# A change to a kernel

A Trainium2 kernel in raw Bass. Each change is traced through the code before it is run; then its result is given, and at the end why.

## The inputs

The reference program's inputs, by name, type and shape:

~~~text
x: float32 [16, 112, 256]
ctx_1024: float32 [16, 375, 256]
L0_attn_wq: float32 [256, 64]
L0_attn_bq: float32 [64]
L0_attn_wk: float32 [256, 64]
L0_attn_bk: float32 [64]
L0_attn_wv: float32 [256, 64]
L0_attn_bv: float32 [64]
L0_attn_wo: float32 [64, 256]
L0_attn_bo: float32 [256]
L0_xattn_Wqkv: float32 [256, 768]
L0_xattn_bqkv: float32 [768]
L0_xattn_Wqkv_aux: float32 [256, 768]
L0_xattn_bqkv_aux: float32 [768]
L0_xattn_Wo: float32 [256, 256]
L0_xattn_bo: float32 [256]
L0_xattn_g: float32 [16]
L0_ffn_W_exp: float32 [256, 1024]
L0_ffn_b_exp: float32 [1024]
L0_ffn_up_weights: float32 [10, 512, 2, 2]
L0_ffn_up_bias: float32 [1024]
L0_ffn_down_weights: float32 [10, 512, 2, 2]
L0_ffn_W_con: float32 [1024, 256]
L0_ffn_b_con: float32 [256]
L0_ffn_down_bias: float32 [256]
L1_attn_qkv_w: float32 [768, 256]
L1_attn_out_w: float32 [256, 256]
L1_xattn_W_q: float32 [256, 256]
L1_xattn_W_kv: float32 [256, 512]
L1_ffn_w_gate: float32 [704, 256]
L1_ffn_w_up: float32 [704, 256]
L1_ffn_w_down: float32 [256, 704]
~~~

## The kernel

This version passes the check below. Parts that the changes do not touch are left out, as marked.

~~~python
from contextlib import ExitStack
import concourse.bass as bass
from concourse import mybir
F32 = mybir.dt.float32
BF16 = mybir.dt.bfloat16
I32 = mybir.dt.int32
ACT = mybir.ActivationFunctionType
ALU = mybir.AluOpType
AX = mybir.AxisListType
B, T, D = 16, 112, 256
TC, KT = 375, 125
NK = TC // KT
KD = D // 128
G = 4
NG = B // G
H, HD = 16, 16
HS = 64
HID = 1024
NHT = HID // 128
FF = 704
BLK = 16
LN_EPS = 1e-5
RMS_EPS = 1e-6
MIDS = (0.25, 0.75, 1.25, 1.75, 2.5, 3.5, 5.0)
FINAL = {1: ("a_x", NG), 2: ("x_x", B), 3: ("f_x", B), 4: ("r_x", B), 5: ("c_x", B), 6: ("m_x", B)}
NORMS = {"a": 0, "x": NG, "f": NG + B, "r": 2 * NG + B, "c": 2 * NG + 2 * B, "m": 2 * NG + 3 * B}
TURNS = {"a": 0, "x": NG, "r": NG + B, "c": NG + 2 * B}
CROSS = {"x": 0, "c": B}
HEADS = {"x": 0, "r": B, "c": 2 * B}
class Sems:
    def __init__(self, nc, ctx):
        self.nc, self.ctx, self.made = nc, ctx, {}
    def __call__(self, name):
        if name not in self.made:
            self.made[name] = self.ctx.enter_context(self.nc.semaphore(name))
        return self.made[name]
def bcast(ap, dim, n):
    shape = list(ap.shape)
    shape.insert(dim, n)
    return ap.unsqueeze(dim).broadcast_to(shape)
def build(nc, a, c, out, parts=6):
    with ExitStack() as ctx:
        def sb(name, shape, dt=F32):
            return ctx.enter_context(nc.sbuf_tensor(name, shape, dt))
        def ps(name, shape, dt=F32):
            return ctx.enter_context(nc.psum_tensor(name, shape, dt))
        s = Sems(nc, ctx)
        PS = ps("PS", [128, 4, 512])
        PT = ps("PT", [128, 2, 512])
        PO = ps("PO", [128, 2, 512])
        X = sb("X", [T, B, D])
        ident = sb("ident", [128, 128])
        identb = sb("identb", [T, T], BF16)
        causal = sb("causal", [T, T])
        causal4 = sb("causal4", [T, 4, T], BF16)
        headmask = sb("headmask", [128, 8])
        headsum = sb("headsum", [128, 128])
        cosq = sb("cosq", [128, T])
# ... lines 59 to 85 left out
        c_wv = sb("c_wv", [128, KD, D])
        m_wgu = sb("m_wgu", [128, KD, 2, FF])
        m_wd = sb("m_wd", [128, 6, D])
        m_rs = sb("m_rs", [128, 64])
        stats = sb("stats", [T, G, 6])
        meanvar = sb("meanvar", [T, G, 2])
        logvar = sb("logvar", [T, G])
        rstd = sb("rstd", [T, G])
        xn = sb("xn", [T, G, D])
        xnT = sb("xnT", [128, KD, G * T])
        tick_v = sb("tick_v", [1, 1])
        tick_g = sb("tick_g", [1, 3])
# ... lines 98 to 113 left out
        xnall = sb("xnall", [128, B, D])
        big = sb("big", [128, 8704])
        def ln_vector(v, n, src, w, nb, dst=None):
            for j in range(nb):
                last = v.bn_stats(stats[:, j, :], src(j))
# ... lines 119 to 129 left out
        def ln_scalar(act, n, w, nb):
            act.wait_ge(s("ln_meanvar"), w + NORMS[n])
            act.activation(logvar[:, 0:nb], meanvar[:, 0:nb, 1], ACT.Ln,
                           bias=eps_ln[0:T, :]).then_inc(s("ln_logvar"), 1)
            act.wait_ge(s("ln_logvar"), w + NORMS[n])
            act.activation(rstd[:, 0:nb], logvar[:, 0:nb], ACT.Exp,
                           scale=-0.5).then_inc(s("ln_rstd"), 1)
        def ln_tensor(pe, n, w, nb, src=xn):
            pe.wait_ge(s("ln_xn"), w + NORMS[n])
            for k in range(KD):
                for j in range(nb):
                    last = pe.transpose(PS[:, k, j * T:(j + 1) * T], src[:, j, k * 128:(k + 1) * 128],
                                        ident[0:T, 0:T])
            last.then_inc(s("ln_tr"), 1)
        def ln_copy(act, n, w, nb):
            act.wait_ge(s("ln_tr"), w + TURNS[n])
            act.activation(xnT[:, :, 0:nb * T], PS[:, 0:KD, 0:nb * T], ACT.Copy).then_inc(s("ln_xnT"), 1)
        def take_wait(gp):
            gp.tensor_tensor(tick_g[:, 0:1], tick_g[:, 1:2], tick_g[:, 2:3], ALU.add)
        def p1_vector(v):
            with v.Fori(0, NG, 1) as g:
# ... lines 151 to 154 left out
                v.tensor_scalar(kT[0:HS, 0, 0:G * T], PS[0:HS, 3, 0:G * T], a_bqk[:, 1:2], None,
                                ALU.add).then_inc(s("a_k"), 1)
                v.tensor_tensor(p1v, PO[0:T, 0, 0:G * HS].rearrange("p (j h) -> p j h", j=G),
                                bcast(a_bv[:], 1, G), ALU.add).then_inc(s("a_v"), 1)
                v.wait_ge(s("a_scores"), w)
                v.scalar_tensor_tensor(out=p1s, in0=PT[0:T, 0, 0:G * T].rearrange("p (j k) -> p j k", j=G),
                                       scalar=HS ** -0.5, in1=bcast(causal[:], 1, G),
                                       op0=ALU.mult, op1=ALU.add).then_inc(s("a_masked"), 1)
                v.wait_ge(s("a_masked"), w)
                v.tensor_reduce(negmax[:, 0:G, 0], p1s, AX.X, ALU.max, negate=True).then_inc(s("a_max"), 1)
# ... lines 165 to 169 left out
                for j in range(G):
                    last = v.scalar_tensor_tensor(out=Xg[:, g, j, :], in0=PS[0:T, j // 2, (j % 2) * D:(j % 2 + 1) * D],
                                                  scalar=rden[:, 0, j:j + 1], in1=Xg[:, g, j, :],
                                                  op0=ALU.mult, op1=ALU.add)
                last.then_inc(s("a_x"), 1)
        def p1_gpsimd(gp):
            with gp.Fori(0, NG, 1) as g:
                gp.wait_ge(s("ln_xn"), g + 1 + NORMS["a"])
                take_wait(gp)
                gp.tensor_tensor(Xg[:, g, :, :], Xg[:, g, :, :], bcast(a_bo[:], 1, G),
                                 ALU.add).then_inc(s("a_xb"), 1)
        def p1_scalar(act):
            with act.Fori(0, NG, 1) as g:
# ... lines 183 to 193 left out
                act.wait_ge(s("a_ptr"), w)
                act.activation(p1pT, PT[0:T, 1, 0:G * T], ACT.Copy).then_inc(s("a_pT"), 1)
                act.wait_ge(s("a_z"), w)
                act.activation(p1z, PO[0:HS, 1, 0:G * T], ACT.Copy).then_inc(s("a_zT"), 1)
        def p1_tensor(pe):
            with pe.Fori(0, NG, 1) as g:
# ... lines 200 to 232 left out
        NP = H // 2
        ctx_tiles = a["ctx_1024"].rearrange("b (k p) d -> b p k d", p=KT)
        def ctx_load(sp, n, count):
            with sp.Fori(0, count, 1) as b:
                sp.wait_ge(s("ctx_tr"), b + 1 + CROSS[n])
                sp.dma_start(ctxn[:], ctx_tiles[b + 1]).then_inc(s("ctx"), 16)
        def ctx_tensor(pe, n, b):
            pe.wait_ge(s("ctx"), b * 16 + 16 * (CROSS[n] + 1))
            for k in range(KD):
                for t in range(NK):
                    last = pe.transpose(PS[:, 2 + k, t * KT:(t + 1) * KT], ctxn[:, t, k * 128:(k + 1) * 128],
                                        ident[0:KT, 0:KT])
            last.then_inc(s("ctx_tr"), 1)
        def queries_gpsimd(gp, n, b):
            gp.wait_ge(s("queries"), b + 1 + HEADS[n])
            for m in range(KD):
                last = gp.tensor_tensor(qm[:, m * 8:(m + 1) * 8, :], bcast(qT[:, m, 0:T], 1, 8),
                                        bcast(headmask[:], 2, T), ALU.mult)
            last.then_inc(s("queries_by_head"), 1)
        def project_tensor(pe, n, b, wo, n_o):
            pe.wait_ge(s(n + "_o"), b * n_o + n_o)
            for k in range(KD):
                last = pe.transpose(PT[:, 0, k * T:(k + 1) * T],
                                    o_main[:].rearrange("p h e -> p (h e)")[:, k * 128:(k + 1) * 128], ident[0:T, 0:T])
            last.then_inc(s("heads_otr"), 1)
            pe.wait_ge(s("heads_oT"), b + 1 + HEADS[n])
            for k in range(KD):
                last = pe.matmul(PO[0:T, 0, 0:D], oT[:, k, :], wo[:, k, :], start=k == 0, stop=k == KD - 1)
            last.then_inc(s("heads_out"), 1)
        def project_scalar(act, n, b):
            act.wait_ge(s("heads_otr"), b + 1 + HEADS[n])
            act.activation(oT[:].rearrange("p k t -> p (k t)"), PT[:, 0, 0:KD * T], ACT.Copy).then_inc(s("heads_oT"), 1)
        def residual_vector(v, n, b):
            v.wait_ge(s("heads_out"), b + 1 + HEADS[n])
            v.tensor_tensor(X[:, b, :], PO[0:T, 0, 0:D], X[:, b, :], ALU.add).then_inc(s(n + "_x"), 1)
        def p2_tensor(pe):
            def scores(b, i):
                for e in range(2):
                    h = 2 * i + e
                    last = pe.matmul(PS[0:T, 2 * (i % 2) + e, 0:T + TC], qm[:, h, :], kT[:, h // 8, :],
                                     start=True, stop=True)
                last.then_inc(s("x_scores"), 1)
            def weigh(b, i):
                pe.wait_ge(s("x_pTs"), b * NP + (i + 1))
                pe.wait_ge(s("x_pTv"), b * NP + (i + 1))
                for e in range(2):
                    h = 2 * i + e
                    pe.matmul(PO[0:T, 0, h * HD:(h + 1) * HD], probT[0:T, e, NK, :], vv[0:T, NK, h, 0:HD],
                              start=True, stop=True)
                    for t in range(NK):
                        last = pe.matmul(PO[0:T, 1, h * HD:(h + 1) * HD], probT[:, e, t, :], vv[:, t, h, 0:HD],
                                         start=t == 0, stop=t == NK - 1)
                last.then_inc(s("x_pv"), 1)
# ... lines 286 to 355 left out
        def p2_vector(v):
            with v.Fori(0, B, 1) as b:
# ... lines 358 to 362 left out
                v.tensor_scalar(kT[:, 1, 0:T], PS[:, 1, 0:T], x_bqk[:, 1, 1:2], None, ALU.add)
                v.tensor_scalar(kT[:, 1, T:T + TC], PS[:, 1, T:T + TC], x_bka[:, 1:2], None, ALU.add).then_inc(s("x_kT"), 1)
                v.wait_ge(s("x_vp"), w)
                v.tensor_tensor(vv[0:T, NK, :, 0:HD], PO[0:T, 0, 0:D].rearrange("p (h e) -> p h e", h=H),
# ... lines 367 to 372 left out
                def maxima(i):
                    v.wait_ge(s("x_scores"), b * NP + (i + 1))
                    for part, (lo, hi) in enumerate(((0, T), (T, T + TC))):
                        last = v.tensor_reduce(negmax[:, 2 * i:2 * i + 2, part],
                                               PS[0:T, 2 * (i % 2):2 * (i % 2) + 2, lo:hi], AX.X, ALU.max, negate=True)
                    last.then_inc(s("x_max"), 1)
                maxima(0)
                for i in range(NP):
# ... lines 381 to 385 left out
                    v.tensor_copy(probT[:, 1, :, :].rearrange("p t q -> p (t q)"),
                                  PT[0:KT, 1, 0:(NK + 1) * T]).then_inc(s("x_pTv"), 1)
                v.wait_ge(s("x_probs"), b * NP + NP)
                v.reciprocal(rden[:], sums[:]).then_inc(s("x_o"), 1)
                v.wait_ge(s("x_o"), b * 4 + 1)
                v.tensor_tensor(rden[:], rden[:], x_gate[:], ALU.mult).then_inc(s("x_o"), 1)
                v.wait_ge(s("x_o"), b * 4 + 2)
                v.wait_ge(s("x_pv"), b * NP + NP)
                v.tensor_tensor(o_main[:], PO[0:T, 0, 0:D].rearrange("p (h e) -> p h e", h=H),
                                bcast(rden[:, 0, :], 2, HD), ALU.mult)
                v.tensor_tensor(o_aux[:], PO[0:T, 1, 0:D].rearrange("p (h e) -> p h e", h=H),
                                bcast(rden[:, 1, :], 2, HD), ALU.mult).then_inc(s("x_o"), 1)
                v.wait_ge(s("x_o"), b * 4 + 3)
                v.tensor_tensor(o_main[:], o_main[:], o_aux[:], ALU.add).then_inc(s("x_o"), 1)
                v.wait_ge(s("x_xb"), w)
                residual_vector(v, "x", b)
        def p2_gpsimd(gp):
            with gp.Fori(0, B, 1) as b:
                gp.wait_ge(s("ln_xn"), b + 1 + NORMS["x"])
                take_wait(gp)
                gp.tensor_tensor(X[:, b, :], X[:, b, :], x_bo[:], ALU.add).then_inc(s("x_xb"), 1)
                queries_gpsimd(gp, "x", b)
        def norm_all_vector(v, n):
            with v.Fori(0, NG, 1) as g:
                ln_vector(v, n, lambda j: Xg[:, g, j, :], g + 1, G, dst=lambda j: xnallg[:, g, j, :])
        def norm_all_scalar(act, n):
            with act.Fori(0, NG, 1) as g:
                ln_scalar(act, n, g + 1, G)
        def p3_tensor(pe):
            with pe.Fori(0, NG, 1) as g:
# ... lines 416 to 431 left out
                for j in range(G):
                    if j >= 2:
                        pe.wait_ge(s("f_x"), g * G + (j - 1))
                    for t in range(NHT):
                        last = pe.matmul(PO[0:T, j % 2, 0:D], hT[:, t, j * T:(j + 1) * T], f_down[:, t, :],
                                         start=t == 0, stop=t == NHT - 1)
                    last.then_inc(s("f_y"), 1)
        def p3_scalar(act):
            with act.Fori(0, NG, 1) as g:
                for t in range(NHT):
                    act.wait_ge(s("f_hp"), g * NHT + (t + 1))
                    act.activation(hT[:, t, :], PS[:, t % 4, 0:G * T], ACT.Gelu,
                                   bias=f_hb[:, t:t + 1]).then_inc(s("f_h"), 1)
        def p3_vector(v):
            with v.Fori(0, NG, 1) as g:
                w = g + 1
                v.wait_ge(s("f_tr"), w + 1)
                v.tensor_copy(xnT[:], PT[:, :, 0:G * T]).then_inc(s("f_xnT"), 1)
                v.wait_ge(s("f_xb"), w)
                for j in range(G):
                    v.wait_ge(s("f_y"), g * G + (j + 1))
                    v.tensor_tensor(Xg[:, g, j, :], PO[0:T, j % 2, 0:D], Xg[:, g, j, :], ALU.add).then_inc(s("f_x"), 1)
        def p3_gpsimd(gp):
            gp.sem_inc(s("f_tr"), 1)
            with gp.Fori(0, NG, 1) as g:
                w = g + 1
                gp.wait_ge(s("ln_xn"), w + NORMS["f"])
                gp.wait_ge(s("f_tr"), w)
                take_wait(gp)
                gp.tensor_copy(xn[:], xnallg[:, g, :, :]).then_inc(s("f_xs"), 1)
                gp.tensor_tensor(Xg[:, g, :, :], Xg[:, g, :, :], bcast(f_bo[:], 1, G), ALU.add).then_inc(s("f_xb"), 1)
        NQ = H // 4
        prob4 = prob[:].rearrange("p s e c -> p s (e c)")[:, :, 0:4 * T]
        probT4 = probT[:].rearrange("p s t q -> p s (t q)")
        def p4_tensor(pe):
            def scores(b, i):
                pe.matmul(PS[0:T, i % 2, 0:4 * T], identb[:], causal4[:].rearrange("p h k -> p (h k)"),
                          start=True, stop=False, skip_group_check=True)
                for e in range(4):
                    h = 4 * i + e
                    last = pe.matmul(PS[0:T, i % 2, e * T:(e + 1) * T], qm[:, h, :], kT[:, h // 8, 0:T],
                                     start=False, stop=e == 3, skip_group_check=True)
                last.then_inc(s("r_scores"), 1)
            def weigh(b, i):
                pe.wait_ge(s("r_pT"), b * NQ + (i + 1))
                for e in range(4):
                    h = 4 * i + e
                    last = pe.matmul(PO[0:T, 0, h * HD:(h + 1) * HD], probT4[0:T, i % 2, e * T:(e + 1) * T],
                                     vv[0:T, NK, h, 0:HD], start=True, stop=True)
                last.then_inc(s("r_pv"), 1)
# ... lines 482 to 510 left out
        def p4_scalar(act):
            with act.Fori(0, B, 1) as b:
# ... lines 513 to 518 left out
                for i in range(NQ):
# ... lines 520 to 525 left out
                    act.wait_ge(s("r_ptr"), b * NQ + (i + 1))
                    act.activation(probT4[0:T, i % 2, :], PT[0:T, i % 2, 0:4 * T], ACT.Copy).then_inc(s("r_pT"), 1)
                project_scalar(act, "r", b)
        def p4_vector(v):
            with v.Fori(0, B, 1) as b:
# ... lines 531 to 535 left out
                v.tensor_tensor(rot[:, 1, :, :], PS[:, 3, 0:4 * T].rearrange("p (i t) -> p i t", i=4),
                                bcast(sinq[:], 1, 4), ALU.mult).then_inc(s("r_rot"), 1)
                v.wait_ge(s("r_rot"), w)
                v.tensor_tensor(qT[:, :, 0:T], rot[:, 0, 0:2, :], rot[:, 1, 0:2, :], ALU.add)
                v.tensor_tensor(kT[:, :, 0:T], rot[:, 0, 2:4, :], rot[:, 1, 2:4, :], ALU.add).then_inc(s("queries"), 1)
                for i in range(NQ):
                    v.wait_ge(s("r_scores"), b * NQ + (i + 1))
# ... lines 543 to 549 left out
                v.tensor_tensor(o_main[:], PO[0:T, 0, 0:D].rearrange("p (h e) -> p h e", h=H),
                                bcast(rden[:, 0, :], 2, HD), ALU.mult).then_inc(s("r_o"), 1)
                residual_vector(v, "r", b)
        def p4_gpsimd(gp):
            with gp.Fori(0, B, 1) as b:
                queries_gpsimd(gp, "r", b)
        NT5 = NQ * NK
        prob5 = big[:, 0:2 * NK * 4 * T].rearrange("p (s t q) -> p s t q", s=2, t=NK)
        def p5_tensor(pe):
            def scores(b, n):
                i, t = n // NK, n % NK
                pe.matmul(PS[0:KT, n % 4, 0:4 * T], kT[:, i // 2, T + t * KT:T + (t + 1) * KT],
                          qm[:, 4 * i:4 * i + 4, :].rearrange("p h q -> p (h q)"),
                          start=True, stop=True).then_inc(s("c_scores"), 1)
            def weigh(b, i):
                pe.wait_ge(s("c_probs"), b * NT5 + (i + 1) * NK)
                for e in range(4):
                    h = 4 * i + e
                    for t in range(NK):
                        last = pe.matmul(PO[0:T, 0, h * (HD + 1):(h + 1) * (HD + 1)],
                                         prob5[0:KT, i % 2, t, e * T:(e + 1) * T], vv[:, t, h, :],
                                         start=t == 0, stop=t == NK - 1)
                last.then_inc(s("c_pv"), 1)
            with pe.Fori(0, B, 1) as b:
                w = b + 1
                ln_tensor(pe, "c", w, 1)
# ... lines 576 to 578 left out
                for m in range(KD):
                    for k in range(KD):
                        pe.matmul(PS[:, m, 0:T], c_wq[:, k, m * 128:(m + 1) * 128], xnT[:, k, 0:T],
                                  start=k == 0, stop=k == KD - 1)
                    for k in range(KD):
# ... lines 584 to 586 left out
                for t in range(NK):
                    dst = PO[0:KT, 1, t * D:(t + 1) * D] if t < 2 else PT[0:KT, 1, 0:D]
                    for k in range(KD):
                        last = pe.matmul(dst, ctxT[:, k, t * KT:(t + 1) * KT], c_wv[:, k, :],
                                         start=k == 0, stop=k == KD - 1)
                last.then_inc(s("c_vp"), 1)
# ... lines 593 to 608 left out
        def p5_scalar(act):
            with act.Fori(0, B, 1) as b:
                w = b + 1
                ln_scalar(act, "c", w, 1)
# ... lines 613 to 616 left out
                act.activation(sq[:], PS[:, 2:4, 0:T + TC], ACT.Ln, scale=1.0 / HD, bias=eps_rms[:]).then_inc(s("c_ln"), 1)
                act.wait_ge(s("c_ln"), w)
                act.activation(sq[:], sq[:], ACT.Exp, scale=-0.5).then_inc(s("c_rs"), 1)
                for n in range(NT5):
                    i, t = n // NK, n % NK
                    act.wait_ge(s("c_scores"), b * NT5 + (n + 1))
                    if t == 0 and i >= 2:
                        act.wait_ge(s("c_pv"), b * NQ + (i - 1))
                    act.activation(prob5[0:KT, i % 2, t, :], PS[0:KT, n % 4, 0:4 * T], ACT.Exp).then_inc(s("c_probs"), 1)
        def p5_vector(v):
            with v.Fori(0, B, 1) as b:
                w = b + 1
                ln_vector(v, "c", lambda j: X[:, b, :], w, 1)
                v.wait_ge(s("ctx_tr"), w + CROSS["c"])
                v.tensor_copy(ctxT[:], PS[:, 2:4, 0:TC]).then_inc(s("ctxT"), 1)
                v.wait_ge(s("c_vp"), w)
                for t in range(NK):
                    src = PO[0:KT, 1, t * D:(t + 1) * D] if t < 2 else PT[0:KT, 1, 0:D]
                    last = v.tensor_copy(vv[:, t, :, 0:HD], src.rearrange("p (h e) -> p h e", h=H))
                last.then_inc(s("c_v"), 1)
                v.wait_ge(s("c_rs"), w)
                v.tensor_tensor(qT[:, :, 0:T], PS[:, 0:2, 0:T], sq[:, :, 0:T], ALU.mult).then_inc(s("queries"), 1)
                v.tensor_tensor(kT[:, :, T:T + TC], PS[:, 0:2, T:T + TC], sq[:, :, T:T + TC], ALU.mult).then_inc(s("c_kT"), 1)
                v.wait_ge(s("c_pv"), b * NQ + NQ)
                o5 = PO[0:T, 0, 0:H * (HD + 1)].rearrange("p (h e) -> p h e", h=H)
                v.reciprocal(rden[:, 0, :], o5[:, :, HD]).then_inc(s("c_o"), 1)
                v.wait_ge(s("c_o"), b * 2 + 1)
                v.tensor_tensor(o_main[:], o5[:, :, 0:HD], bcast(rden[:, 0, :], 2, HD), ALU.mult).then_inc(s("c_o"), 1)
                v.wait_ge(s("c_o"), b * 2 + 2)
                v.tensor_tensor(X[:, b, :], o_main[:].rearrange("p h e -> p (h e)"), X[:, b, :], ALU.add).then_inc(s("c_x"), 1)
        def p5_gpsimd(gp):
            with gp.Fori(0, B, 1) as b:
                queries_gpsimd(gp, "c", b)
        def quantize(v, done, at, src, dst, rs, sc, xr, xa, sg, cc):
            k = [0]
            def step(ins):
                ins.then_inc(done, 1)
                k[0] += 1
                v.wait_ge(done, at + k[0])
            step(v.tensor_reduce(sc, src, AX.X, ALU.max, apply_absolute_value=True))
            step(v.tensor_scalar(sc, sc, 1.0 / 6.0, 1e-12, ALU.mult, ALU.max))
            step(v.reciprocal(rs, sc))
            step(v.tensor_tensor(xr, src, bcast(rs, 2, BLK), ALU.mult))
            v.tensor_scalar(sg, xr, 0.0, None, ALU.is_ge)
            step(v.scalar_tensor_tensor(out=xa, in0=xr, scalar=-1.0, in1=xr, op0=ALU.mult, op1=ALU.max))
            v.tensor_scalar(sg, sg, 2.0, -1.0, ALU.mult, ALU.add)
            v.tensor_scalar(cc, xa, MIDS[6], 4.0, ALU.is_gt, ALU.mult)
            step(v.tensor_scalar(xr, xa, MIDS[5], 2.0, ALU.is_gt, ALU.mult))
            step(v.tensor_tensor(cc, cc, xr, ALU.add))
            step(v.tensor_scalar(xr, xa, MIDS[4], 2.0, ALU.is_gt, ALU.mult))
            step(v.tensor_tensor(cc, cc, xr, ALU.add))
            for m in MIDS[0:4]:
                step(v.scalar_tensor_tensor(out=cc, in0=xa, scalar=m, in1=cc, op0=ALU.is_gt, op1=ALU.add))
            step(v.scalar_tensor_tensor(out=cc, in0=cc, scalar=0.5, in1=sg, op0=ALU.mult, op1=ALU.mult))
            step(v.tensor_tensor(dst, cc, bcast(sc, 2, BLK), ALU.mult))
            return k[0]
        NQB = FF // BLK
        NTD = -(-FF // 128)
        FH = FF // 2
        xq = big[0:T, 0:D]
        gated = big[0:T, 256:256 + FF]
        hid = big[0:T, 1024:1024 + FF]
        qwork = [big[:, 2048 + i * 1024:2048 + (i + 1) * 1024] for i in range(4)]
        hqT = big[:, 6144:6144 + 6 * T].rearrange("p (t q) -> p t q", t=6)
        NQX = 15
        def blocks(ap, n):
            return ap[:, 0:n * BLK].rearrange("p (n e) -> p n e", e=BLK)
        def p6_tensor(pe):
            with pe.Fori(0, B, 1) as b:
                w = b + 1
                pe.wait_ge(s("m_q"), b * (NQX + 1 + NQX) + NQX)
                for k in range(KD):
                    last = pe.transpose(PT[:, 0, k * T:(k + 1) * T], xq[:, k * 128:(k + 1) * 128], ident[0:T, 0:T])
                last.then_inc(s("m_tr"), 1)
                pe.wait_ge(s("m_xT"), w)
                for gu in range(2):
                    for i in range(2):
                        for k in range(KD):
                            last = pe.matmul(PS[0:T, 2 * gu + i, 0:FH], xnT[:, k, 0:T],
                                             m_wgu[:, k, gu, i * FH:(i + 1) * FH], start=k == 0, stop=k == KD - 1)
                last.then_inc(s("m_gu"), 1)
                pe.wait_ge(s("m_q"), b * (NQX + 1 + NQX) + (NQX + 1 + NQX))
                for t in range(NTD):
                    n = min(128, FF - t * 128)
                    last = pe.transpose(PT[0:n, t // 4, (t % 4) * T:(t % 4 + 1) * T], hid[:, t * 128:t * 128 + n],
                                        ident[0:T, 0:T])
                last.then_inc(s("m_htr"), 1)
                pe.wait_ge(s("m_hT"), w)
                for t in range(NTD):
                    n = min(128, FF - t * 128)
                    last = pe.matmul(PO[0:T, 0, 0:D], hqT[0:n, t, :], m_wd[0:n, t, :], start=t == 0, stop=t == NTD - 1)
                last.then_inc(s("m_out"), 1)
        def p6_scalar(act):
            with act.Fori(0, B, 1) as b:
                w = b + 1
                act.wait_ge(s("m_tr"), w)
                act.activation(xnT[:, :, 0:T], PT[:, 0, 0:KD * T].rearrange("p (k t) -> p k t", k=KD),
                               ACT.Copy).then_inc(s("m_xT"), 1)
                act.wait_ge(s("m_gu"), w)
                act.activation(gated.rearrange("p (i n) -> p i n", i=2), PS[0:T, 0:2, 0:FH], ACT.Silu).then_inc(s("m_silu"), 1)
                act.wait_ge(s("m_htr"), w)
                act.activation(hqT[:, 0:4, :], PT[:, 0, 0:4 * T].rearrange("p (t q) -> p t q", t=4), ACT.Copy)
                act.activation(hqT[:, 4:6, :], PT[:, 1, 0:2 * T].rearrange("p (t q) -> p t q", t=2),
                               ACT.Copy).then_inc(s("m_hT"), 1)
        def p6_vector(v):
            with v.Fori(0, B, 1) as b:
                w = b + 1
                at = b * (NQX + 1 + NQX)
                n = quantize(v, s("m_q"), at, xnall[0:T, b, :].rearrange("p (n e) -> p n e", e=BLK), blocks(xq, 16),
                             m_rs[0:T, 0:16], m_sc[0:T, 0:16], *[blocks(q[0:T], 16) for q in qwork])
                assert n == NQX
                v.wait_ge(s("m_silu"), w)
                v.tensor_tensor(hid.rearrange("p (i n) -> p i n", i=2), PS[0:T, 2:4, 0:FH],
                                gated.rearrange("p (i n) -> p i n", i=2), ALU.mult).then_inc(s("m_q"), 1)
                v.wait_ge(s("m_q"), at + (NQX + 1))
                quantize(v, s("m_q"), at + (NQX + 1), blocks(hid, NQB), blocks(hid, NQB),
                         m_rs[0:T, 0:NQB], m_sc[0:T, 0:NQB], *[blocks(q[0:T], NQB) for q in qwork])
                v.wait_ge(s("m_out"), w)
                v.tensor_tensor(X[:, b, :], PO[0:T, 0, 0:D], X[:, b, :], ALU.add).then_inc(s("m_x"), 1)
        NS = 7
        W2 = 2 * NHT
        pair_sel = xnall[0:64, 0:7, :].rearrange("p k (r f) -> p k r f", r=2)
        pong = xnall[:].rearrange("p b d -> p (b d)")[:, 1792:1792 + NHT * (D + 1)].rearrange("p (t d) -> p t d", t=NHT)
        o = 0
        perm = big[:, 0:NS * 256].rearrange("p (k r f) -> p k r f", k=NS, r=2)
        stage = big[:, 1792:1792 + 2048].rearrange("p (u f) -> p u f", u=W2)
        chain = big[:, 3840:3840 + 2048].rearrange("p (u f) -> p u f", u=W2)
        wexpT = big[:, 5888:5888 + NHT * (D + 1)].rearrange("p (t d) -> p t d", t=NHT)
        pair_w = big[0:64, 7944:7944 + NS * W2 * 4].rearrange("p (k u c) -> p k u c", k=NS, u=W2)
        row_w = big[:, 8392:8392 + NS * W2 * 2].rearrange("p (k u c) -> p k u c", k=NS, u=W2)
        raw_r = big[:, 0:8 * D].rearrange("p (m d) -> p m d", m=8)
        raw_gu = big[0:88, 0:4096].rearrange("p (g t d) -> p g t d", g=2, t=8)
        raw_d = xnall[:].rearrange("p b d -> p (b d)")[:, 0:2 * FF].rearrange("p (m k) -> p m k", m=2)
        raw_kv = sb("raw_kv", [128, KD, 2 * D])
        high_w = sb("high_w", [128, 2, 3, 4, 4])
        f_upb = sb("f_upb", [128, NHT])
        m_sc = sb("m_sc", [128, 64])
        swork = [big[:, 4096 + i * 1024:4096 + (i + 1) * 1024] for i in range(4)]
        def setup_loads_1(sp):
            sp.dma_start(f_up[:], a["L0_ffn_W_exp"].rearrange("(k p) n -> p k n", p=128)).then_inc(s("ld_f"), 16)
            sp.dma_start(f_down[:], a["L0_ffn_W_con"].rearrange("(t p) n -> p t n", p=128)).then_inc(s("ld_f"), 16)
            for i, n in enumerate(("up", "down")):
                src = a[f"L0_ffn_{n}_weights"]
                for k in range(NS):
                    sp.dma_start(pair_w[:, k, i * NHT:(i + 1) * NHT, :],
                                 src[k].rearrange("(t p) r c -> p t (r c)", p=64)).then_inc(s("ld_f"), 16)
                for k in range(3):
                    sp.dma_start(high_w[:, i, k, :, :],
                                 src[NS + k].rearrange("(q p) r c -> p q (r c)", p=128)).then_inc(s("ld_f"), 16)
            sp.dma_start(perm, c["perm"]).then_inc(s("ld_f"), 16)
            sp.dma_start(pair_sel, c["pair_sel"]).then_inc(s("ld_f"), 16)
            sp.dma_start(wexpT[:, :, D], a["L0_ffn_b_exp"].rearrange("(t p) -> p t", p=128)).then_inc(s("ld_f"), 16)
            sp.dma_start(f_upb[:], a["L0_ffn_up_bias"].rearrange("(t p) -> p t", p=128)).then_inc(s("ld_f"), 16)
            sp.dma_start(f_bo[:], a["L0_ffn_b_con"].partition_broadcast(T)).then_inc(s("ld_f"), 16)
            sp.dma_start(f_bd[:], a["L0_ffn_down_bias"].partition_broadcast(T)).then_inc(s("ld_f"), 16)
        NF = 2 + 2 * (NS + 3) + 6
# ... lines 773 to 793 left out
        def fold_tensor(pe):
            pe.wait_ge(s("ld_f"), 16 * NF)
            for k in range(NS):
                for r in range(2):
                    last = pe.matmul(PT[:, 0, k * 32:(k + 1) * 32], pair_sel[:, k, r, :],
                                     pair_w[:, k, :, 2 * r:2 * r + 2], start=r == 0, stop=r == 1)
            last.then_inc(s("row_wp"), 1)
            for n, k in enumerate(reversed(range(NS))):
# ... lines 802 to 804 left out
                for u in range(W2):
                    before = ident[:] if n == 0 else chain[:, u, :]
                    left, right = stage[:, u, :], before
                    if k == 0 and u >= NHT:
# ... lines 809 to 812 left out
            for t in range(NHT):
                for k in range(KD):
                    last = pe.transpose(PS[:, t // 2, (t % 2) * D + k * 128:(t % 2) * D + (k + 1) * 128],
                                        f_up[:, k, t * 128:(t + 1) * 128], ident[:])
            last.then_inc(s("wexp_tr"), 1)
            pe.wait_ge(s("wexpT"), 1)
# ... lines 819 to 839 left out
        def fold_vector(v):
            v.wait_ge(s("ld_f"), 16 * NF)
            v.wait_ge(s("row_wp"), 1)
            v.tensor_copy(row_w, PT[:, 0, 0:NS * 32].rearrange("p (k u c) -> p k u c", k=NS, u=W2)).then_inc(s("row_w"), 1)
            v.wait_ge(s("row_w"), 1)
            for n, k in enumerate(reversed(range(NS))):
# ... lines 846 to 850 left out
            done = [0]
            def high(src, dst, i, k, width):
                pairs = [(lo, lo | 1 << k) for lo in range(NHT) if not lo >> k & 1]
                def coef(q, r, col):
                    at = 2 * r + col if i == 0 else 2 * col + r
                    return high_w[:, i, k, q, at:at + 1]
# ... lines 857 to 860 left out
                done[0] += 1
                v.wait_ge(s("high"), done[0])
                for q, ab in enumerate(pairs):
                    for r in range(2):
# ... lines 865 to 868 left out
                done[0] += 1
                v.wait_ge(s("high"), done[0])
            v.wait_ge(s("up_lowc"), 2)
            high(wexpT, pong, 0, 0, D + 1)
            high(pong, wexpT, 0, 1, D + 1)
            high(wexpT, pong, 0, 2, D + 1)
            v.tensor_tensor(f_hb[:], pong[:, :, D], f_upb[:], ALU.add).then_inc(s("high"), 1)
            done[0] += 1
            v.wait_ge(s("high"), done[0])
            v.wait_ge(s("up_tr"), 1)
            high(f_down, pong, 1, 2, D)
            high(pong, f_down, 1, 1, D)
            high(f_down, pong, 1, 0, D)
        def setup_loads_2(sp):
            sp.dma_start(raw_kv[:], a["L1_xattn_W_kv"].rearrange("(k p) n -> p k n", p=128)).then_inc(s("ld_r"), 16)
            sp.dma_start(c_wq[:], a["L1_xattn_W_q"].rearrange("(k p) n -> p k n", p=128)).then_inc(s("ld_r"), 16)
            sp.wait_ge(s("down_lowc"), 2)
            sp.dma_start(raw_r[:, 0:6, :], a["L1_attn_qkv_w"].rearrange("(m p) d -> p m d", p=128)).then_inc(s("ld_r"), 16)
            sp.dma_start(raw_r[:, 6:8, :], a["L1_attn_out_w"].rearrange("(m p) d -> p m d", p=128)).then_inc(s("ld_r"), 16)
            sp.dma_start(raw_d, a["L1_ffn_w_down"].rearrange("(m p) k -> p m k", p=128)).then_inc(s("ld_d"), 16)
            sp.wait_ge(s("r_wtr"), 1)
            for i, n in enumerate(("gate", "up")):
                sp.dma_start(raw_gu[:, i, :, :], a["L1_ffn_w_" + n].rearrange("(t p) d -> p t d", p=88)).then_inc(s("ld_d"), 16)
        def weights_tensor(pe):
# ... lines 893 to 899 left out
            for i in range(2):
                pe.wait_ge(s("m_wcopy"), i + 1)
                pe.wait_ge(s("m_wq"), NQX * 2 * (i + 1))
                for k in range(KD):
                    for t in range(8):
# ... lines 905 to 907 left out
            pe.wait_ge(s("m_wcopy"), 3)
            pe.wait_ge(s("m_wq"), NQX * 6)
            for t in range(NTD):
                n = min(128, FF - t * 128)
# ... lines 912 to 915 left out
        def weights_vector(v):
# ... lines 917 to 935 left out
            for i in range(2):
                for half in range(2):
                    src = raw_gu[:, i, 4 * half:4 * half + 4, :].rearrange("p t (n e) -> p (t n) e", e=BLK)
                    at += quantize(v, s("m_wq"), at, src, src, m_rs[0:88, 0:64], m_sc[0:88, :],
                                   *[blocks(q[0:88], 64) for q in swork])
            for m in range(2):
                src = raw_d[:, m, :].rearrange("p (n e) -> p n e", e=BLK)
                at += quantize(v, s("m_wq"), at, src, src, m_rs[:, 0:NQB], m_sc[:, 0:NQB],
                               *[blocks(q, NQB) for q in swork])
            for i in range(2):
                v.wait_ge(s("m_wtr"), i + 1)
                for k in range(KD):
                    for j in range(2):
                        last = v.tensor_copy(m_wgu[:, k, i, j * FH:(j + 1) * FH], PS[:, 2 * k + j, 0:FH])
                last.then_inc(s("m_wcopy"), 1)
            v.wait_ge(s("m_wtr"), 3)
# ... lines 952 to 954 left out
        Xg = X[:].rearrange("p (g j) d -> p g j d", j=G)
        xnallg = xnall[0:T].rearrange("p (g j) d -> p g j d", j=G)
        hT = big[:, 0:NHT * G * T].rearrange("p (t q) -> p t q", t=NHT)
        rot = big[:, 0:2 * 4 * T].rearrange("p (r i t) -> p r i t", r=2, i=4)
        sq = sb("sq", [128, KD, T + TC])
        p1v = sb("p1v", [T, G, HS])[:]
# ... lines 961 to 964 left out
        NCONST, NW = 6, 10
        block = ctx.enter_context(nc.Block())
        @block.sync
        def _(sp):
            with nc.allow_non_contiguous_dma(reason="small biases, feature on partition"):
                sp.dma_start(X[:], a["x"].rearrange("b t d -> t b d")).then_inc(s("ld_x"), 16)
                for i, n in enumerate(("wq", "wk")):
                    sp.dma_start(a_wqk[:, :, i, :], a["L0_attn_" + n].rearrange("(k p) h -> p k h", p=128)).then_inc(s("ld_a"), 16)
                sp.dma_start(a_wv[:], a["L0_attn_wv"].rearrange("(k p) h -> p k h", p=128)).then_inc(s("ld_a"), 16)
                sp.dma_start(a_wo[:], a["L0_attn_wo"]).then_inc(s("ld_a"), 16)
                sp.dma_start(a_bqk[:, 0:1], a["L0_attn_bq"].unsqueeze(1)).then_inc(s("ld_a"), 16)
                sp.dma_start(a_bqk[:, 1:2], a["L0_attn_bk"].unsqueeze(1)).then_inc(s("ld_a"), 16)
                sp.dma_start(a_bv[:], a["L0_attn_bv"].partition_broadcast(T)).then_inc(s("ld_a"), 16)
                sp.dma_start(a_bo[:], a["L0_attn_bo"].partition_broadcast(T)).then_inc(s("ld_a"), 16)
                for t, src in ((x_w, a["L0_xattn_Wqkv"]), (x_wa, a["L0_xattn_Wqkv_aux"][:, D:3 * D]), (x_wo, a["L0_xattn_Wo"])):
                    sp.dma_start(t[:], src.rearrange("(k p) n -> p k n", p=128)).then_inc(s("ld_w"), 16)
                for i in range(2):
                    sp.dma_start(x_bqk[:, i, :], a["L0_xattn_bqkv"][i * D:(i + 1) * D].rearrange("(m p) -> p m", p=128)).then_inc(s("ld_w"), 16)
                sp.dma_start(x_bka[:], a["L0_xattn_bqkv_aux"][D:2 * D].rearrange("(m p) -> p m", p=128)).then_inc(s("ld_w"), 16)
                sp.dma_start(x_bv[:], a["L0_xattn_bqkv"][2 * D:3 * D].partition_broadcast(T)).then_inc(s("ld_w"), 16)
                sp.dma_start(x_bva[:], a["L0_xattn_bqkv_aux"][2 * D:3 * D].partition_broadcast(KT)).then_inc(s("ld_w"), 16)
                sp.dma_start(x_bo[:], a["L0_xattn_bo"].partition_broadcast(T)).then_inc(s("ld_w"), 16)
                sp.dma_start(x_g[:], a["L0_xattn_g"].partition_broadcast(T)).then_inc(s("ld_w"), 16)
                setup_loads_1(sp)
                setup_loads_2(sp)
            sp.dma_start(ctxn[:], ctx_tiles[0]).then_inc(s("ctx"), 16)
            ctx_load(sp, "x", B - 1)
            sp.wait_ge(s("ctx_tr"), B)
            sp.dma_start(ctxn[:], ctx_tiles[0]).then_inc(s("ctx"), 16)
            ctx_load(sp, "c", B - 1)
            sp.wait_ge(s(FINAL[parts][0]), FINAL[parts][1])
            sp.dma_start(out.rearrange("b t d -> t b d"), X[:]).then_inc(s("stored"), 16)
            sp.wait_ge(s("stored"), 16)
        @block.gpsimd
        def _(gp):
            gp.memset(tick_g[:], 0.0).then_inc(s("tick"), 1)
            gp.wait_ge(s("tick"), 1)
            for t, n in ((ident, "ident"), (causal, "causal"), (headmask, "headmask"), (headsum, "headsum")):
                gp.dma_start(t[:], c[n]).then_inc(s("ld_c"), 16)
            gp.dma_start(cosq[:], c["cos"]).then_inc(s("ld_c"), 16)
            gp.dma_start(sinq[:], c["sin"]).then_inc(s("ld_c"), 16)
            gp.wait_ge(s("ld_a"), 16 * 8)
            gp.wait_ge(s("ld_c"), 16 * NCONST)
            gp.wait_ge(s("ld_w"), 16 * NW)
            gp.wait_ge(s("ld_f"), 16 * NF)
            gp.tensor_tensor(f_bo[:], f_bo[:], f_bd[:], ALU.add).then_inc(s("f_bias"), 1)
            p1_gpsimd(gp)
            p2_gpsimd(gp)
            gp.wait_ge(s("f_bias"), 1)
            p3_gpsimd(gp)
            p4_gpsimd(gp)
            p5_gpsimd(gp)
        @block.scalar
        def _(act):
            act.wait_ge(s("ld_a"), 16 * 8)
            act.wait_ge(s("ld_w"), 16 * NW)
            act.wait_ge(s("consts"), 3)
            act.preload_act_table_set("natural_log_exp_and_others")
            act.activation(x_gate[:, 1, :], x_g[:], ACT.Exp, scale=-1.0).then_inc(s("gate_exp"), 1)
            fold_scalar(act)
            p1_scalar(act)
            p2_scalar(act)
            norm_all_scalar(act, "f")
            act.preload_act_table(ACT.Gelu)
            p3_scalar(act)
            act.preload_act_table_set("natural_log_exp_and_others")
            p4_scalar(act)
            p5_scalar(act)
            norm_all_scalar(act, "m")
            act.preload_act_table(ACT.Silu)
            p6_scalar(act)
        @block.vector
        def _(v):
            v.memset(eps_ln[:], LN_EPS).then_inc(s("consts"), 1)
            v.memset(eps_rms[:], RMS_EPS).then_inc(s("consts"), 1)
            v.memset(PT[:], 0.0).then_inc(s("consts"), 1)
            v.wait_ge(s("ld_x"), 16)
            v.wait_ge(s("ld_a"), 16 * 8)
            v.wait_ge(s("ld_c"), 16 * NCONST)
            v.wait_ge(s("ld_w"), 16 * NW)
            v.tensor_copy(identb[:], ident[0:T, 0:T]).then_inc(s("consts"), 1)
            v.tensor_scalar(causal4[:], bcast(causal[:], 1, 4), 1e19, None, ALU.mult).then_inc(s("consts"), 1)
            v.wait_ge(s("gate_exp"), 1)
            v.tensor_scalar(x_gate[:, 1, :], x_gate[:, 1, :], 1.0, None, ALU.add).then_inc(s("gate"), 1)
            v.wait_ge(s("gate"), 1)
            v.reciprocal(x_gate[:, 1, :], x_gate[:, 1, :]).then_inc(s("gate"), 1)
            v.wait_ge(s("gate"), 2)
            v.tensor_scalar(x_gate[:, 0, :], x_gate[:, 1, :], -1.0, 1.0, ALU.mult, ALU.add).then_inc(s("gate"), 1)
            fold_vector(v)
            weights_vector(v)
            v.wait_ge(s("w_done"), 2)
            p1_vector(v)
            v.wait_ge(s("gate"), 3)
            p2_vector(v)
            v.wait_ge(s("x_x"), B)
            norm_all_vector(v, "f")
            p3_vector(v)
            v.wait_ge(s("f_x"), B)
            p4_vector(v)
            v.wait_ge(s("r_x"), B)
            p5_vector(v)
            v.wait_ge(s("c_x"), B)
            norm_all_vector(v, "m")
            v.wait_ge(s("ln_xn"), NG + NORMS["m"])
            p6_vector(v)
        @block.tensor
        def _(pe):
            pe.wait_ge(s("ld_a"), 16 * 8)
            pe.wait_ge(s("ld_c"), 16 * NCONST)
            pe.wait_ge(s("ld_w"), 16 * NW)
            pe.wait_ge(s("consts"), 5)
            fold_tensor(pe)
            weights_tensor(pe)
            p1_tensor(pe)
            p2_tensor(pe)
            p3_tensor(pe)
            p4_tensor(pe)
            p5_tensor(pe)
            p6_tensor(pe)
def constants():
    import numpy as np
    c = {}
    c["ident"] = np.eye(128, dtype=np.float32)
    up = np.triu(np.ones((T, T), np.float32), 1)
    c["causal"] = up * np.float32(-1e11)
    head = np.arange(128) // HD
    c["headmask"] = (head[:, None] == np.arange(8)[None, :]).astype(np.float32) * np.float32(HD ** -0.5)
    c["headsum"] = (head[:, None] == head[None, :]).astype(np.float32)
    freq = 1.0 / np.float32(10000.0) ** (np.arange(0, HD, 2, dtype=np.float32) / np.float32(HD))
    angle = np.outer(np.arange(T, dtype=np.float32), freq.astype(np.float32)).astype(np.float32)
    rows = angle.T[(np.arange(128) % HD) % (HD // 2)]
    c["cos"], c["sin"] = np.cos(rows).astype(np.float32), np.sin(rows).astype(np.float32)
    p = np.arange(128)
    perm, sel = np.zeros((128, 7, 2, 128), np.float32), np.zeros((64, 7, 2, 128), np.float32)
    for k in range(7):
        perm[p, k, 0, p & ~(1 << k)] = 1
        perm[p, k, 1, p | (1 << k)] = 1
        sel[((p >> (k + 1)) << k) + (p & ((1 << k) - 1)), k, (p >> k) & 1, p] = 1
    c["perm"], c["pair_sel"] = perm, sel
    return c
def kernel(**inputs):
# ... lines 1106 to 1111 left out
    for name, value in inputs.items():
        v = _np.ascontiguousarray(value)
        arrays[f"in_{name}"] = v
        args[name] = nc.dram_tensor(f"in_{name}", v.shape, _mybir.dt.from_np(v.dtype), kind="ExternalInput").ap()
    for name, v in constants().items():
        arrays[f"const_{name}"] = v
        consts[name] = nc.dram_tensor(f"const_{name}", v.shape, _mybir.dt.from_np(v.dtype), kind="ExternalInput").ap()
    out = nc.dram_tensor("out", (B, T, D), F32, kind="ExternalOutput").ap()
# ... lines 1120 to 1123 left out
~~~

## The check

Each version is built for the chip and then run in the instruction-level simulator with its race detector on. The run must end, and the outputs must be finite and agree with the reference within bounds. A version can fail by a data race, a semaphore race, a deadlock, NaN or inf, wrong values, a read of memory that it has not written, or a refusal by the build. The simulator fills memory that was never written with NaN and refuses most reads of bytes that still belong to an earlier tile. The race detector takes semaphore waits and drains, with what follows from them, as order. Queue order serves between TensorE's matmuls and transposes, except in the row-tile case below; on another engine it does not order a compute instruction's write after an earlier compute instruction's read, whatever the distance. It also counts as data races, when nothing orders them, two engines on one PSUM bank and 32-partition quadrant, reads included; two matmuls from different row tiles of one tiling mode into one bank and quadrant; and two Pool instructions in which different Q7 cores both read or both write the same 16 partitions, the cores being counted from each operand's start partition. A wait on an engine's compute instruction covers its earlier compute instructions. Most reads of SBUF or PSUM bytes last written under another tensor's name are refused, padding included.

## Change 1, to the kernel above

~~~diff
--- before.py
+++ after.py
@@ -22,7 +22,7 @@
 LN_EPS = 1e-5
 RMS_EPS = 1e-6
 MIDS = (0.25, 0.75, 1.25, 1.75, 2.5, 3.5, 5.0)
-FINAL = {1: ("a_x", NG), 2: ("x_x", B), 3: ("f_x", B), 4: ("r_x", B), 5: ("c_x", B), 6: ("m_x", B)}
+FINAL = {1: ("a_x", NG), 2: ("x_x", B), 3: ("f_x", B), 4: ("r_x", B), 5: ("c_x", B), 6: ("m_x", B + 1)}
 NORMS = {"a": 0, "x": NG, "f": NG + B, "r": 2 * NG + B, "c": 2 * NG + 2 * B, "m": 2 * NG + 3 * B}
 TURNS = {"a": 0, "x": NG, "r": NG + B, "c": NG + 2 * B}
 CROSS = {"x": 0, "c": B}
@@ -676,63 +676,92 @@
         xq = big[0:T, 0:D]
         gated = big[0:T, 256:256 + FF]
         hid = big[0:T, 1024:1024 + FF]
-        qwork = [big[:, 2048 + i * 1024:2048 + (i + 1) * 1024] for i in range(4)]
-        hqT = big[:, 6144:6144 + 6 * T].rearrange("p (t q) -> p t q", t=6)
+        prod = big[0:T, 1792:1792 + FF]
+        qwork = [big[:, 2560 + i * 1024:2560 + (i + 1) * 1024] for i in range(4)]
+        hqT = big[:, 6656:6656 + 6 * T].rearrange("p (t q) -> p t q", t=6)
         NQX = 15
         def blocks(ap, n):
             return ap[:, 0:n * BLK].rearrange("p (n e) -> p n e", e=BLK)
         def p6_tensor(pe):
-            with pe.Fori(0, B, 1) as b:
-                w = b + 1
-                pe.wait_ge(s("m_q"), b * (NQX + 1 + NQX) + NQX)
+            def gate_up(b):
+                pe.wait_ge(s("m_xs"), b + 1)
                 for k in range(KD):
-                    last = pe.transpose(PT[:, 0, k * T:(k + 1) * T], xq[:, k * 128:(k + 1) * 128], ident[0:T, 0:T])
+                    last = pe.transpose(PO[:, 1, k * T:(k + 1) * T], xq[:, k * 128:(k + 1) * 128], ident[0:T, 0:T])
                 last.then_inc(s("m_tr"), 1)
-                pe.wait_ge(s("m_xT"), w)
+                pe.wait_ge(s("m_xT"), b + 1)
+                pe.wait_ge(s("m_h"), b + 1)
                 for gu in range(2):
                     for i in range(2):
                         for k in range(KD):
                             last = pe.matmul(PS[0:T, 2 * gu + i, 0:FH], xnT[:, k, 0:T],
                                              m_wgu[:, k, gu, i * FH:(i + 1) * FH], start=k == 0, stop=k == KD - 1)
                 last.then_inc(s("m_gu"), 1)
-                pe.wait_ge(s("m_q"), b * (NQX + 1 + NQX) + (NQX + 1 + NQX))
+            def down(b):
+                pe.wait_ge(s("m_hq"), NQX * (b + 1))
                 for t in range(NTD):
                     n = min(128, FF - t * 128)
                     last = pe.transpose(PT[0:n, t // 4, (t % 4) * T:(t % 4 + 1) * T], hid[:, t * 128:t * 128 + n],
                                         ident[0:T, 0:T])
                 last.then_inc(s("m_htr"), 1)
-                pe.wait_ge(s("m_hT"), w)
+                pe.wait_ge(s("m_hT"), b + 1)
+                pe.wait_ge(s("m_x"), b + 1)
                 for t in range(NTD):
                     n = min(128, FF - t * 128)
                     last = pe.matmul(PO[0:T, 0, 0:D], hqT[0:n, t, :], m_wd[0:n, t, :], start=t == 0, stop=t == NTD - 1)
                 last.then_inc(s("m_out"), 1)
+            gate_up(0)
+            with pe.Fori(0, B - 1, 1) as b:
+                gate_up(b + 1)
+                down(b)
+            down(B - 1)
         def p6_scalar(act):
-            with act.Fori(0, B, 1) as b:
-                w = b + 1
-                act.wait_ge(s("m_tr"), w)
-                act.activation(xnT[:, :, 0:T], PT[:, 0, 0:KD * T].rearrange("p (k t) -> p k t", k=KD),
+            def gate(b):
+                act.wait_ge(s("m_tr"), b + 2)
+                act.activation(xnT[:, :, 0:T], PO[:, 1, 0:KD * T].rearrange("p (k t) -> p k t", k=KD),
                                ACT.Copy).then_inc(s("m_xT"), 1)
-                act.wait_ge(s("m_gu"), w)
+                act.wait_ge(s("m_gu"), b + 1)
                 act.activation(gated.rearrange("p (i n) -> p i n", i=2), PS[0:T, 0:2, 0:FH], ACT.Silu).then_inc(s("m_silu"), 1)
-                act.wait_ge(s("m_htr"), w)
+            def turn(b):
+                act.wait_ge(s("m_htr"), b + 1)
                 act.activation(hqT[:, 0:4, :], PT[:, 0, 0:4 * T].rearrange("p (t q) -> p t q", t=4), ACT.Copy)
                 act.activation(hqT[:, 4:6, :], PT[:, 1, 0:2 * T].rearrange("p (t q) -> p t q", t=2),
                                ACT.Copy).then_inc(s("m_hT"), 1)
+            gate(0)
+            with act.Fori(0, B - 1, 1) as b:
+                gate(b + 1)
+                turn(b)
+            turn(B - 1)
+        def p6_quantize_tokens(v):
+            with v.Fori(0, NG, 1) as g:
+                src = xnallg[:, g, :, :].rearrange("p j (n e) -> p (j n) e", e=BLK)
+                n = quantize(v, s("m_xq"), g * NQX, src, src, m_rs[0:T, :], m_sc[0:T, :],
+                             *[blocks(q[0:T], G * D // BLK) for q in qwork])
+                assert n == NQX
         def p6_vector(v):
-            with v.Fori(0, B, 1) as b:
-                w = b + 1
-                at = b * (NQX + 1 + NQX)
-                n = quantize(v, s("m_q"), at, xnall[0:T, b, :].rearrange("p (n e) -> p n e", e=BLK), blocks(xq, 16),
-                             m_rs[0:T, 0:16], m_sc[0:T, 0:16], *[blocks(q[0:T], 16) for q in qwork])
-                assert n == NQX
-                v.wait_ge(s("m_silu"), w)
-                v.tensor_tensor(hid.rearrange("p (i n) -> p i n", i=2), PS[0:T, 2:4, 0:FH],
-                                gated.rearrange("p (i n) -> p i n", i=2), ALU.mult).then_inc(s("m_q"), 1)
-                v.wait_ge(s("m_q"), at + (NQX + 1))
-                quantize(v, s("m_q"), at + (NQX + 1), blocks(hid, NQB), blocks(hid, NQB),
+            def hidden(b):
+                v.wait_ge(s("m_silu"), b + 1)
+                v.tensor_tensor(prod.rearrange("p (i n) -> p i n", i=2), PS[0:T, 2:4, 0:FH],
+                                gated.rearrange("p (i n) -> p i n", i=2), ALU.mult).then_inc(s("m_h"), 1)
+                v.wait_ge(s("m_h"), b + 2)
+                quantize(v, s("m_hq"), b * NQX, blocks(prod, NQB), blocks(hid, NQB),
                          m_rs[0:T, 0:NQB], m_sc[0:T, 0:NQB], *[blocks(q[0:T], NQB) for q in qwork])
-                v.wait_ge(s("m_out"), w)
+            def add(b):
+                v.wait_ge(s("m_out"), b + 1)
                 v.tensor_tensor(X[:, b, :], PO[0:T, 0, 0:D], X[:, b, :], ALU.add).then_inc(s("m_x"), 1)
+            hidden(0)
+            with v.Fori(0, B - 1, 1) as b:
+                hidden(b + 1)
+                add(b)
+            add(B - 1)
+        def p6_gpsimd(gp):
+            gp.sem_inc(s("m_tr"), 1)
+            gp.sem_inc(s("m_h"), 1)
+            gp.sem_inc(s("m_x"), 1)
+            with gp.Fori(0, B, 1) as b:
+                gp.wait_ge(s("m_xq"), NG * NQX)
+                gp.wait_ge(s("m_tr"), b + 1)
+                take_wait(gp)
+                gp.tensor_copy(xq, xnall[0:T, b, :]).then_inc(s("m_xs"), 1)
         NS = 7
         W2 = 2 * NHT
         pair_sel = xnall[0:64, 0:7, :].rearrange("p k (r f) -> p k r f", r=2)
@@ -1014,6 +1043,7 @@
             p3_gpsimd(gp)
             p4_gpsimd(gp)
             p5_gpsimd(gp)
+            p6_gpsimd(gp)
         @block.scalar
         def _(act):
             act.wait_ge(s("ld_a"), 16 * 8)
@@ -1066,6 +1096,7 @@
             v.wait_ge(s("c_x"), B)
             norm_all_vector(v, "m")
             v.wait_ge(s("ln_xn"), NG + NORMS["m"])
+            p6_quantize_tokens(v)
             p6_vector(v)
         @block.tensor
         def _(pe):
~~~

### Trace

1. The hunks, in order.
 - `FINAL[6]`: the store now waits `m_x` >= B + 1 = 17.
 - `big`: new `prod` at columns 1792..2496; `qwork` moves to 2560..6656; `hqT` to 6656..7328.
 - `p6_tensor`: split into `gate_up` and `down`, skewed by one batch. Token transposes go to PO bank 1. New waits on `m_xs`, `m_h`, `m_hq`, `m_x`.
 - `p6_scalar`: `gate` and `turn`, skewed alike.
 - `p6_quantize_tokens`: new, in place on `xnall`, 4 groups, semaphore `m_xq`.
 - `p6_vector`: `hidden` and `add`, skewed; the product goes to `prod`, the quantized result to `hid`.
 - `p6_gpsimd`: new; seeds `m_tr`, `m_h`, `m_x` with 1 each and copies a batch into `xq`.
 - Two call sites, in the Pool and Vector blocks.

2. Layout of `big`. `xq` is 0..256, `gated` 256..960, `hid` 1024..1728, `prod` 1792..2496, then four work areas of 1024 up to 6656, and `hqT` of 6 * 112 = 672 up to 7328. The tensor has 8704 columns. Nothing overlaps, and all the bytes stay under one name.

3. Shapes of the token quantization. `src` is `[112, 64, 16]`, as G * D / BLK = 64. `m_rs` and `m_sc` are 64 wide and each work area holds 64 * 16 = 1024. One call makes 15 increments: 4 up to `xr`, 1 for `xa`, 4 through the second `tensor_tensor(cc, cc, xr)`, 4 thresholds, 2 last, which agrees with `NQX`. Group g starts at 15g, so `m_xq` ends at 60, which Pool awaits as `NG * NQX`. The input is ordered by `v.wait_ge(s("ln_xn"), NG + NORMS["m"])`.

4. Could the work areas at 2560 hit `prob5`, which reaches column 2688, while TensorE still reads it? In `p5_vector` Vector waits `c_pv` at `b * NQ + NQ`, so all the weighted sums of batch 15 have finished. The same order reaches Pool's first write of `xq` through `m_xq`. Closed.

5. Seeds. `m_tr` is 1 after Pool's `sem_inc`. Pool's copy b waits `m_tr` >= b + 1: copy 0 passes on the seed, copy 1 needs 2, so the transposes of batch 0 have read `xq`. Scalar's `gate(0)` waits 2, the seed and one transpose group. For `m_h`, `gate_up(0)` waits 1; could Vector's increment satisfy it in place of the seed? `hidden(0)` needs `m_silu`, hence `m_gu`, which lies behind that very wait. For `m_x`, `down(0)` waits 1 and `add(0)` lies behind `m_out` of `down(0)`. The 16 adds bring `m_x` to 17, matching `FINAL`. No ambiguity.

6. Pool legality. `gp.tensor_copy(xq, xnall[0:T, b, :])` is SBUF to SBUF, both from partition 0, so each Q7 core works on its own 16 partitions. Its readers wait on `m_xs`. PSUM is not involved.

7. PO bank 1. `gate_up(b+1)` writes it after TensorE waited `m_xT` >= b + 1 in `gate_up(b)`, so Scalar's read has ended. `add` reads bank 0 only. The `xnT` write of batch b + 1 waits `m_tr` >= b + 3, an increment after the matmuls of batch b on the TensorE queue; the Trainium skill's PSUM page states that matmuls start and complete in program order. Closed.

8. PS and `gated`. `gate_up(b+1)` waits `m_h` >= b + 2: seed plus the products of batches 0..b. That product read PS banks 2 and 3 and `gated`, after Silu had read banks 0 and 1. So the new matmuls and the next Silu, which waits `m_gu` >= b + 2, follow every old reader. Closed.

9. PT, `hqT`, PO bank 0. `down(b+1)` transposes into PT after the `m_hT` wait in `down(b)`. `turn(b+1)` overwrites `hqT` after `m_htr` >= b + 2, which covers the earlier matmuls. `down(b)` waits `m_x` >= b + 1, so `add(b-1)` has read PO bank 0. Closed.

10. `prod`. The product of batch b + 1 overwrites it on Vector. Its last read in batch b is `step(v.tensor_tensor(xr, src, bcast(rs, 2, BLK), ALU.mult))`, and `step` waits for that. The read after the write follows `v.wait_ge(s("m_h"), b + 2)`. Closed.

11. `hid`: is it free when Vector rewrites it? The writer is the last step of `quantize`: `step(v.tensor_tensor(dst, cc, bcast(sc, 2, BLK), ALU.mult))` with dst `blocks(hid, NQB)`. The reader is `down(b)`: `pe.transpose(PT[0:n, t // 4, ...], hid[:, t * 128:t * 128 + n], ...)`, after `pe.wait_ge(s("m_hq"), NQX * (b + 1))`.
 First trip, b = 0. Vector finishes `hidden(0)`, `m_hq` = 15, and enters `hidden(1)`. TensorE runs `gate_up(1)`, whose last matmul brings `m_gu` to 2, and then `down(0)`, which reads `hid`. Scalar in `gate(1)` sees `m_gu` >= 2 and brings `m_silu` to 2. Vector passes `m_silu` >= 2, multiplies, passes `m_h` >= 3 on its own increment, and takes 15 steps waiting only on `m_hq`, its own semaphore. The fifteenth writes `hid`.

12. Does any wait carry the end of `down(0)`'s transposes back to that write? Their increment is `m_htr`, awaited by Scalar in `turn(0)`, which comes after `gate(1)`; the `m_silu` increment that Vector took precedes it. `m_out` of `down(0)` is awaited in `add(0)`, which stands after `hidden(1)` in Vector's loop. `m_gu` = 2 was raised before `down(0)` on TensorE. No path exists.

13. Was it ordered before the change? The old loop waited `m_out` for batch b before starting batch b + 1, so the reads of `hid` had ended. The skew puts `hidden(b + 1)` before `add(b)` and loses that wait. The same gap recurs in a middle trip: at b = 7, `hidden(8)` writes `hid` with only `m_silu` >= 9 and own increments behind it, while `down(7)` reads. It also recurs on the last loop trip, b = 14, with `hidden(15)` against `down(14)`.

14. Does the timing matter? Fourteen Vector steps probably outlast six transposes, so the values may well be right in a simulated run. The race detector counts waits and drains, not elapsed time, and two different engines are involved here.

15. Deadlock. At b = 0 TensorE's `gate_up(1)` needs `m_xs` 2, `m_h` 2 and `m_xT` 2, all reachable without `down(0)`; `down(0)` needs `m_hq` 15, `m_hT` 1 and `m_x` 1, where `turn(0)` follows `gate(1)`. Vector's `add(0)` needs `m_out` 1. No cycle; the final `down(15)`, `turn(15)` and `add(15)` match.

16. Weighing. Memory layout, seeds and PSUM reuse close. The unordered write of `hid` by Vector against TensorE's reads of the previous batch holds on every schedule as a missing order and is met on the first loop trip. The forecast is a data race on `hid` in SBUF.

Verdict before the run: it fails with a data race (chance of passing: 5 in 100).

### Result

The version failed with a data race.

~~~text
RaceCondition: Single-core race (core 0)
WRITE(big) without proper synchronization with prior op READ(big) which is PE instruction #5999, but this WRITE is only synchronized with PE instructions through #5998.
Prior Instruction I-2924 :  PE Matmult wait:S[m_hq]>=R[PE_tmp_2921] out=[dt.float32@PT_set:[[1024, 128], [1, 112]]] in=[dt.float32@ident_set:[[128, 112], [1, 112]], dt.float32@big_set+1024:[[8704, 112], [1, 128]]] start_tensor_calc=True stop_tensor_calc=True is_transpose=True tile_size=(128, 128) tile_position=(0, 0) 
Current Instruction I-1940 : DVE TensorTensor wait:S[m_hq]>=R[DVE_tmp_1937] out=[dt.float32@big_set+1024:[[8704, 112], [1, 704]]] in=[dt.float32@big_set+5632:[[8704, 112], [1, 704]], dt.float32@m_sc_set:[[64, 112], [1, 44], [0, 16]]] op=AluOpType.mult  update:S[m_hq]++1
~~~

## Trying a fix

Steps 11 to 13 found it: I-1940 is the Vector product writing `hid` (`big` column 1024), and I-2924, TensorE #5999, is the first unawaited transpose reading it; Vector's knowledge ends at #5998. Vector must await `m_htr` for batch b before `hidden(b + 1)`.

~~~diff
--- before.py
+++ after.py
@@ -751,4 +751,5 @@
             hidden(0)
             with v.Fori(0, B - 1, 1) as b:
+                v.wait_ge(s("m_htr"), b + 1)
                 hidden(b + 1)
                 add(b)
~~~

`m_htr` reaches b + 1 only after all six transposes of `down(b)`, so every later write of `hid` follows them, batch 15 included. They need `m_hq` from `hidden(b)` and, through `gate_up(b + 1)`, `m_h` at b + 2, both raised before the new wait: no cycle. The next `m_htr` increment follows `hidden(b + 1)`, so the count is safe. The skew stays. The risk is a second race hidden behind this one; the other buffers appear ordered. Chance of passing: 92 in 100.

The patched version passed the check.

The pass confirms that `m_htr` orders the writes of `hid`, and that no second fault was hidden, as far as the check sees; the patched version was not run on a chip. The patch cures the fault but orders more than needed: the product and fourteen steps before the write wait too. A wait before the last step alone should be enough. "the Vector product writing `hid`" is wrong: the product writes `prod`; the last multiply of `quantize` writes `hid`.

## Why change 1 failed

A write on one engine after another engine's read needs a wait that covers that read; a wait on an earlier instruction of the reader's queue does not. The check takes only waits and drains as order between engines. Before the change, the `m_out` wait at the end of each batch protected `hid`; so did the next batch's `m_silu` wait, because TensorE then raised that batch's `m_gu` after the transposes.

On a chip the order is missing too: the Trainium skill's overview says engines synchronise only through semaphores. Wrong data would need Vector's 15 steps to outrun a delayed `down(b)`; not run.

The trace in hindsight. Steps 11 and 12 decided it, by following every wait of the writer back to a point before the reads; step 13 found the lost wait. Recounting 15 per `quantize`, 60 for `m_xq`, 17 for `m_x` and the column ranges of `big` gives the same numbers. The patched version's pass, with only the `m_htr` wait added, settles the seeds, Pool's copy and the PSUM reuse as far as the simulator checks them.

To carry over. When a loop is skewed so that one batch's producer runs before the previous batch's final wait, list every single-copy buffer that the wait had protected and check that a wait, direct or through other engines, still leads from its last reader to its next writer; where none does, add one.
